# A change to a kernel

A Trainium2 kernel in raw Bass. Each change is traced through the code before it is run; then its result is given, and at the end why.

## The inputs

From the reference program:

~~~python
kernel_name = 'mk_perceiver_d2_seqx_r4_d91a01'
~~~

The reference program's inputs, by name, type and shape:

~~~text
x: float32 [2, 64, 256]
ctx_2048: float32 [2, 1024, 512]
L0_xattn_Wq: float32 [256, 1024]
L0_xattn_Wkv: float32 [512, 2048]
L0_xattn_null_kv: float32 [2, 64]
L0_xattn_Wout: float32 [1024, 256]
L0_xattn_ln_scale: float32 [256]
L0_xattn_ln_bias: float32 [256]
L0_attn_Wq: float32 [256, 256]
L0_attn_Wk: float32 [256, 256]
L0_attn_Wv: float32 [256, 256]
L0_attn_Wo: float32 [256, 256]
L0_attn_bo: float32 [256]
L0_attn_ln_g: float32 [256]
L0_attn_ln_b: float32 [256]
L0_attn_q_gamma: float32 [64]
L0_attn_k_gamma: float32 [64]
L0_ffn_gate_w1: float32 [256, 256]
L0_ffn_gate_b1: float32 [256]
L0_ffn_gate_w2: float32 [8, 256]
L0_ffn_gate_b2: float32 [8]
L0_ffn_W1: float32 [1024, 256]
L0_ffn_b1: float32 [1024]
L0_ffn_W2: float32 [256, 1024]
L0_ffn_b2: float32 [256]
L0_ffn_TW1: float32 [8, 1024, 256]
L0_ffn_Tb1: float32 [8, 1024]
L0_ffn_TW2: float32 [8, 256, 1024]
L0_ffn_Tb2: float32 [8, 256]
L1_xattn_w_qkv: float32 [768, 256]
L1_xattn_w_proj: float32 [256, 256]
L1_xattn_b_proj: float32 [256]
L1_attn_norm_w: float32 [256]
L1_attn_in_w: float32 [1288, 256]
L1_attn_conv_w: float32 [768, 4]
L1_attn_conv_b: float32 [768]
L1_attn_dt_bias: float32 [8]
L1_attn_A_log: float32 [8]
L1_attn_D_param: float32 [8]
L1_attn_gnorm_w: float32 [512]
L1_attn_out_w: float32 [256, 512]
L1_attn_scorer_w1: float32 [64, 256]
L1_attn_scorer_w2: float32 [1, 64]
L1_attn_summ_w: float32 [64, 256]
L1_attn_q_w: float32 [64, 256]
L1_attn_k_w: float32 [64, 64]
L1_attn_v_w: float32 [256, 64]
L1_attn_gate_w: float32 [256, 512]
L1_ffn_W1: float32 [8, 256, 1024]
L1_ffn_b1: float32 [8, 1024]
L1_ffn_W2: float32 [8, 1024, 256]
L1_ffn_b2: float32 [8, 256]
L1_ffn_Wr: float32 [256, 8]
L1_ffn_br: float32 [8]
~~~

## The kernel

This version passes the check below. Parts that the changes do not touch are left out, as marked.

~~~python
from contextlib import ExitStack
import concourse.bass as bass
import numpy as np
from concourse import mybir
ALU = mybir.AluOpType
ACT = mybir.ActivationFunctionType
F32 = mybir.dt.float32
F32R = mybir.dt.float32r
AX_X = mybir.AxisListType.X
P = 128
B, NQ, DIM = 2, 64, 256
TOK = B * NQ
NCTX, CTX = 1024, 512
KT = DIM // P
# ... lines 15 to 18 left out
PAIRS = H0 // 2
HA = 4
F, E = 1024, 8
FT = F // P
H1, DH1 = 16, 16
DIN, DST, NH, HD = 512, 128, 8, 64
CONV, TAPS = DIN + 2 * DST, 4
CHT = CONV // P
XST = DIN // P
# ... lines 28 to 34 stand in the diff
UNIT = 2048
TERMS = ((0, 0), (0, 1), (1, 0))
UNITS = (["wq", "wk0", "wk1", "wv0", "wv1", "wout", "att", "f1b"] + [f"f1e{e}" for e in range(E)]
         + ["f2b"] + [f"f2e{e}" for e in range(E)] + ["xat", "mb1", "mb2", "mb3"]
         + [f"m1e{e}" for e in range(E)] + [f"m2e{e}" for e in range(E)])
SPLIT = [u for u in UNITS if u[:3] in ("f1e", "f2b", "f2e", "m1e", "m2e")]
RELEASE = {u: n + 1 for n, u in enumerate([u for u in UNITS if u not in SPLIT])}
HALF, SLOTS = UNIT // 2, 4
# ... lines 43 to 87 left out
NCONST = _lay(CONST, [("ident", P), ("neghalf", 1), ("ones", P), ("same", P), ("causal", P), ("tie", P), ("neg", P),
                      ("hmask", 8), ("dec", E), ("fold", NQ), ("headof", 2), ("sum4", 2 * 32),
                      ("ownhead", 32)])
NCOLS = _lay(COLS, [("gate_b1", KT), ("conv_w", CHT * TAPS), ("conv_b", CHT), ("nk", 1), ("gw2", KT * E),
                    ("wr", KT * E), ("D", DIN // P), ("gnorm_w", DIN // P)])
NVECS = _lay(VECS, [("ln_scale", DIM), ("ln_bias", DIM), ("ln_g", DIM), ("ln_b", DIM), ("bo", DIM),
                    ("qk_gamma", 2 * DH0), ("gate_b2", E), ("nv", DH0), ("b_proj", DIM), ("norm_w", DIM),
                    ("dt_bias", NH), ("A_log", NH), ("sw2", SD), ("br", E)])
BIAS1, BIAS2 = (0, F), (F, F + DIM)
BIAS_AT = (0, 32, 64)
NROWS = F + DIM
# ... lines 99 to 109 left out
def plan_places():
    last, plan = {}, []
    def put(unit, place, after=None):
        need = []
        before = last.get(place)
        if before in SPLIT:
# ... lines 116 to 128 left out
    for n, unit in enumerate(units[:freed]):
        place = cycle[n % len(cycle)]
        put(unit, place, after="wout" if n < len(cycle) else None)
    for n in range(NC):
        put(units[freed + n], NR + NA + NB + n, after="xat")
    for n, unit in enumerate(units[freed + NC:]):
# ... lines 135 to 137 left out
PLACE = {unit: place for unit, place, _ in PLAN}
LANDED = {unit: 16 * sum(1 for _, q, _ in PLAN[:n + 1] if q == place) for n, (unit, place, _) in enumerate(PLAN)}
def bc(ap, axis, n):
    shape = list(ap.shape)
    shape.insert(axis, n)
    return ap.unsqueeze(axis).to_broadcast(shape)
def cut(base, at, *free):
    n = 1
    for f in free:
        n *= f
    ap = base[:, at:at + n]
    if len(free) == 1:
        return ap
    axes = "abcd"[:len(free)]
    return ap.rearrange(f"p ({' '.join(axes)}) -> p {' '.join(axes)}", **dict(zip(axes, free)))
ONCE = {
# ... lines 154 to 169 stand in the diff
        def sb(name, *free):
            return stack.enter_context(nc.sbuf_tensor(name, [P, *free], F32))
        names = {}
        def ev(name):
            if name not in names:
                names[name] = stack.enter_context(nc.semaphore(name))
            return names[name]
        ticked = {kind: [] for kind in ONCE}
        def made(name):
            kind = next(k for k, results in ONCE.items() if name in results)
            return ev(kind), ONCE[kind].index(name) + 1
        def tick(name):
            kind = next(k for k, results in ONCE.items() if name in results)
            ticked[kind].append(name)
            assert ticked[kind] == ONCE[kind][:len(ticked[kind])], "ONCE is not in the program's order"
            return ev(kind), 1
# ... lines 186 to 203 left out
        pbuf = sb("pbuf", 4 * 1152)
        work = sb("work", PAIRS * TOK)
# ... lines 206 to 208 left out
        BR = stack.enter_context(nc.sbuf_tensor("bias_rows", [P, NROWS + P], F32R))
# ... lines 210 to 212 left out
        xT = sb("xT", KT, TOK)
        vsb = sb("vsb", DIM)
        small = sb("small", 320)
        def c_(name):
            return const[:, CONST[name][0]:CONST[name][1]]
# ... lines 218 to 229 left out
        ident = c_("ident")
        cw = p_("conv_w").rearrange("p (t k) -> p t k", t=CHT)
        W = [stack.enter_context(nc.psum_tensor(f"W{n}", [P, 1024], F32)) for n in range(4)]
        def bank(n):
            return W[n // 2][:, 512 * (n % 2):512 * (n % 2) + 512]
        st6, mv = cut(small, 0, 6), cut(small, 6, 2)
        ve, rstd = cut(small, 8, 1), cut(small, 9, 1)
        ve2, rstd2 = cut(small, 300, 2), cut(small, 302, 2)
        mx = cut(small, 10, 2)
        zs = cut(small, 12, 2)
        stat = cut(small, 16, ROWT, 2)
        null_s = cut(small, 48, B * PAIRS)
        negm = cut(small, 64, B * PAIRS)
        rinv0, w_null = cut(small, 80, ROWT), cut(small, 96, ROWT)
        ssq, rqk = cut(small, 112, 8), cut(small, 120, 8)
        smax, ssum, srec = cut(small, 128, 4), cut(small, 132, 4), cut(small, 136, 4)
        hmean = cut(small, 140, KT, B)
        gmix = cut(small, 144, B, E)
        selfmax = cut(small, 176, B * PAIRS)
        z1 = cut(small, 192, B * PAIRS, 2)
        z1s, rinv1 = cut(small, 224, B * PAIRS), cut(small, 240, B * PAIRS)
# ... lines 251 to 257 stand in the diff
        hmask = cut(small, 310, 2)
        top = scr[:, UNIT:]
        op = [cut(top, 1024 * n, CT, 4, NQ) for n in range(2)]
        oT0 = cut(top, 2048, PAIRS, TOK)
        probs0 = cut(pbuf, 0, 2, NCTX)
        stage = [cut(top, 3072, CHUNK), cut(pbuf, 2048, CHUNK)] \
            + [cut(fixed, PLACE["wv0"] * UNIT + n * CHUNK, CHUNK) for n in range(2)] \
            + [cut(pbuf, 3072, CHUNK), cut(work, 0, CHUNK)]
        QF = cut(work, 0, PAIRS, TOK)
        NVL = cut(vsb, 0, 2, DH0)
        DW = [cut(hn, P * n, 2, NQ) for n in range(2)]
        gatew = cut(pbuf, 4096, KT, DIM)
# ... lines 270 to 276 left out
        U = cut(work, 0, F)
        HG, HM = cut(pbuf, 0, KT, TOK), cut(pbuf, 256, KT, B * E)
        G3T = BR[:, NROWS:]
        rows_raw = cut(pbuf, 2048, NROWS)
        G3, M3 = cut(pbuf, 1024, 96), cut(pbuf, 1024, 64)
        gtok, mask = G3[:, 0:E + 1], M3[:, 0:E]
        def w_slot(part, p):
            n = p % SLOTS
            return WH[:, n, :] if part == 0 else (WL01[:, n, :] if n < 2 else WL23[:, n - 2, :])
# ... lines 286 to 292 left out
        ROWSUM = [cut(work, 512 * i, 4, B, NQ) for i in range(KT)]
        RB, OT1 = cut(xn, 0, KT, TOK), cut(hn, 0, KT, TOK)
        probs1 = cut(pbuf, 0, 4, 1152)
        XP, C1 = cut(scr, 0, CHT - XST, B, PAD), cut(scr, 832, XST, TOK)
        XC, TH = cut(scr, 1600, CHT, TOK), cut(scr, 2368, CHT, TOK)
        ZS, ZT = cut(scr, 3136, DIN), cut(scr, 3648, DIN)
        DTX = cut(scr, 4672, DIN)
        EX, MT = cut(pbuf, 0, NH, TOK), cut(pbuf, 1024, NH, TOK)
        YA, YSQ = cut(pbuf, 2048, XST, TOK), cut(scr, 3648, XST, TOK)
# ... lines 302 to 310 stand in the diff
            uses67 += [("op_sb", CT * g + c) for c in range(CT)] + [("oT_sb", g)]
        def bank67(kind, n):
            return bank(6 + uses67.index((kind, n)) % 2)
        def q_keys(j, b):
            return W[QK_SET[j]][:, :].rearrange("p (h c b q) -> p c h b q", h=2, c=CT, b=B)[:, :, :, b, :]
        def q_raw(j):
            at = PLACE["wq" if j < PAIRS // 2 else "wk0"] * UNIT + (j % (PAIRS // 2)) * CT * P
            return cut(fixed, at, CT, 2, NQ)
        def q_split(part, j):
            return QP[part][:, :, j, :].rearrange("p c (h q) -> p c h q", h=2)
        def chunk_of(n, part):
            k = n % 4
            return CXT[part][:, k, :] if n % 8 < 4 else CXN[part][:, 2 * k:2 * k + 2, :]
# ... lines 324 to 336 left out
        def _(sync):
            sync.dma_start(x[:, :], x_in).then_inc(ev("x_in"), 16)
            first = CONST["ones"][0]
# ... lines 340 to 347 left out
            def load_keys(half, done):
                part = slice(half * HALF, (half + 1) * HALF)
                sync.dma_start(unit("wk0")[:, part], units_in[UNITS.index("wk0")][:, part]).then_inc(ev(done), 16)
# ... lines 351 to 359 left out
            for n in range(3, len(PLAN)):
# ... lines 361 to 369 left out
                if PLAN[n][0] == "xat":
                    sync.wait_ge(ev("y_ps"), 1)
                    for at in BIAS_AT[0:2]:
                        for raw, (lo, hi) in ((work, BIAS1), (xn, BIAS2)):
# ... lines 374 to 379 left out
        def _(pool):
# ... lines 381 to 387 left out
            def keep_w(part, p):
                if part == 0:
# ... lines 390 to 399 left out
            for n in range(N_RSQRT):
# ... lines 401 to 403 left out
                pool.tensor_tensor(dst, src, c_("neghalf").to_broadcast([P, wide]), ALU.pow)\
# ... lines 405 to 425 left out
                if n == 8:
                    pool.memset(M3, 0.0).then_inc(ev("m3_zero"), 1)
# ... lines 428 to 430 left out
                if n == 6:
# ... lines 432 to 438 left out
                    for n, (raw, (lo, hi)) in enumerate(((work, BIAS1), (xn, BIAS2))):
                        for m, at in enumerate(BIAS_AT[0:2]):
# ... lines 441 to 455 left out
        def _(act):
            turned = [0]
            def keep_xT(ps):
                turned[0] += 1
                act.wait_ge(ev("xT_ps"), turned[0])
                act.copy(xT[:, :, :], ps[:, 0:DIM].rearrange("p (k t) -> p k t", k=KT)).then_inc(ev("xT_sb"), 1)
            def keep_w_hi(u, halves=(0, 1)):
                for p in [half_of(u, n) for n in halves]:
                    act.wait_ge(ev(f"place{PLACE[u]}"), LANDED[u])
                    act.wait_ge(ev(slot_free(p)[0]), slot_free(p)[1])
                    act.copy(w_slot(0, p), half_in(p)).then_inc(ev(hi_done(p)[0]), 1)
# ... lines 467 to 479 left out
            def keep_hi(n):
# ... lines 481 to 485 left out
                act.copy(chunk_of(n, 0), stage_of(n)).then_inc(ev("ctx_hi"), 1)
# ... lines 487 to 490 left out
            def keep_q(j):
                act.wait_ge(ev("qp_ps"), j + 1)
                act.copy(q_raw(j), q_keys(j, 1)).then_inc(ev("q_raw"), 1)
                act.copy(q_split(0, j), q_keys(j, 0)).then_inc(ev("qh_sb"), 1)
            def keep_first_q():
                act.wait_ge(ev("qp_ps"), 1)
                act.copy(q_split(0, 0), q_keys(0, 0)).then_inc(ev("qh_sb"), 1)
# ... lines 498 to 500 left out
                act.copy(q_raw(0), q_keys(0, 1)).then_inc(ev("q_raw"), 1)
            def keep_q_hi(j):
                act.wait_ge(ev("sim_done"), j + 1)
                act.wait_ge(ev("q_raw"), j + 1)
                act.copy(q_split(0, j), q_raw(j)).then_inc(ev("qh_sb"), 1)
# ... lines 506 to 519 left out
            def softmax0(r):
# ... lines 521 to 523 left out
                act.activation(probs0[:, r % 2, :], W[r % 2][:, :], ACT.Exp, bias=negm[:, r:r + 1],
                               accum_out=stat[:, r, 1:2]).then_inc(ev("exp_done"), 1)
# ... lines 526 to 550 left out
            keep_xT(bank(1))
# ... lines 552 to 554 left out
            act.copy(QR, bank(3)[:, 0:DIM]).then_inc(*tick("qr_sb"))
            act.activation(SQ[:, 1], bank(3)[:, 0:DIM], ACT.Square).then_inc(*tick("sqq_ready"))
            act.wait_ge(*made("vA_ps"))
            act.copy(vsb[:, :], bank(6)[:, 0:DIM])
            act.copy(VSW, bank(7)[:, 0:DIM]).then_inc(ev("v_sb"), 1)
            act.wait_ge(*made("qTA_ps"))
            act.copy(QKT[:, 0:2], bank(4)[:, 0:DIM].rearrange("p (t m) -> p t m", t=2)).then_inc(*tick("qTA_sb"))
            act.wait_ge(*made("kTA_ps"))
            act.copy(QKT[:, 2:4], bank(5)[:, 0:DIM].rearrange("p (t m) -> p t m", t=2)).then_inc(*tick("kTA_sb"))
            act.wait_ge(*made("simA_max"))
            act.activation(SA, SA, ACT.Exp, scale=DH0 ** -0.5).then_inc(*tick("simA_exp"))
            keep_w_hi("f1e0", [0])
            act.wait_ge(*made("ptA_ps"))
            act.copy(PTA, bank(5)[:, 0:DIM].rearrange("p (t m) -> p t m", t=2)).then_inc(*tick("ptA_sb"))
            keep_xT(bank(0))
            keep_w_hi("f1e0", [1])
            keep_xT(bank(0))
# ... lines 572 to 574 left out
            for o in range(KT):
                act.activation(HG[:, o, :], bank(1)[:, o * P:(o + 1) * P], ACT.Relu, bias=p_("gate_b1")[:, o:o + 1])\
# ... lines 577 to 579 left out
            for e in range(E):
                for b in range(B):
                    act.mul(XS[0][:, e, :, b * NQ:(b + 1) * NQ], xT[:, :, b * NQ:(b + 1) * NQ], gmix[:, b, e:e + 1])\
# ... lines 583 to 585 left out
                if e == 2:
                    act.wait_ge(ev("gT_ps"), 1)
                    act.copy(G3T[0:96, :], bank(3)[0:96, 0:TOK]).then_inc(*tick("gT_sb"))
# ... lines 589 to 594 left out
            for k in range(KT):
                w = unit("xat")[:, k * 768:k * 768 + 512].rearrange("p (j d) -> p j d", d=32)
                ins = act.copy(WDUP[:, k].rearrange("p n m (j u d) -> p (n m j) u d", j=2, u=2), bc(w, 2, 2))
            ins.then_inc(*tick("xat_dup"))
            act.activation(z1[:, 0, 0:1], c_("neghalf"), ACT.Exp)
            keep_xT(bank(4))
            act.wait_ge(*made("k1_ps"))
            act.copy(K1, bank(7).rearrange("p (m t) -> p m t", m=4)).then_inc(*tick("k1_sb"))
            def keep_own(b, jp):
# ... lines 604 to 607 left out
                act.copy(SELF[:, b].rearrange("p (m j) q -> p m j q", j=2)[:, :, jp, :],
# ... lines 609 to 613 left out
            for r in range(ROWT + 2):
                if r >= 2:
                    q = r - 2
                    for n, (t, bk) in enumerate(((0, 4), (6, 7))):
# ... lines 618 to 620 left out
                        act.copy(PT1[q % 2][:, t:t + 3, :], bank(bk)[:, 0:3 * P].rearrange("p (t m) -> p t m", t=3))\
                            .then_inc(ev("pt1_sbA"), 1)
                if r < ROWT:
# ... lines 624 to 628 left out
                    act.activation(probs1[:, r % 4, 0:NCTX], W[r % 2][:, :], ACT.Exp, bias=negm[:, m:m + 1],
                                   accum_out=z1[:, m, 0:1])
                    if r == 1:
                        act.wait_ge(ev("self_sb"), 4)
                    act.activation(probs1[:, r % 4, NCTX + NQ * b:NCTX + NQ * (b + 1)], SELF[:, b, j, :], ACT.Exp,
                                   bias=negm[:, m:m + 1], accum_out=z1[:, m, 1:2]).then_inc(ev("exp1_done"), 1)
                    if r == 0:
                        act.wait_ge(*made("v1_ps"))
                        act.copy(vsb[:, :], bank(4)[:, 0:DIM]).then_inc(ev("v_sb"), 1)
                        keep_own(1, 0)
            for i in range(KT):
                act.wait_ge(*made(f"rb{i}_ps"))
                act.copy(RB[:, i, :], bank(RB_BANK[i])[:, 0:TOK]).then_inc(*tick(f"rb{i}_sb"))
            act.activation(expA, v_("A_log"), ACT.Exp).then_inc(*tick("expA"))
            for i in range(CHT - XST):
                for k in range(TAPS):
                    act.mul(DIAG[:, i, k, :], ident, cw[:, XST + i, k:k + 1])
                act.mul(DIAG[:, i, TAPS, :], ident, p_("conv_b")[:, XST + i:XST + i + 1])
            for t in range(XST):
                ins = act.mul(DIAG_D[:, t, :], ident, p_("D")[:, t:t + 1])
            ins.then_inc(*tick("diag_ready"))
            keep_xT(bank(0))
            act.wait_ge(*made("dtn_ready"))
            act.activation(dte, dtn, ACT.Exp).then_inc(*tick("dte"))
            act.wait_ge(*made("dte"))
            act.activation(dte, dte, ACT.Ln, bias=1.0).then_inc(*tick("dtl"))
            for t in (2, 3):
                act.wait_ge(ev("raw_ps"), t + 2)
                act.activation(C1[:, t, :], bank(RAW_BANK[t])[:, 0:TOK], ACT.Identity, bias=p_("conv_b")[:, t:t + 1],
                               scale=cw[:, t, TAPS - 1:TAPS]).then_inc(ev("tap3"), 1)
            act.activation(spare, c_("neghalf"), ACT.Exp)
            act.wait_ge(*made("cums_ps"))
            act.copy(cums, bank(4)[:, 0:NH]).then_inc(*tick("cums"))
            act.wait_ge(*made("cums"))
            def decays(hf):
                act.wait_ge(*made(f"decay{hf}_ps"))
                for h in range(4 * hf, 4 * hf + 4):
                    ex = act.activation(EX[:, h, :], W[1][:, h * TOK:(h + 1) * TOK], ACT.Exp, bias=cums[:, h:h + 1])
                ex.then_inc(*tick(f"ex{hf}_ready"))
            def conv_tanh(pair):
                act.wait_ge(ev("conv_done"), pair + 1)
                act.activation(TH[:, 2 * pair:2 * pair + 2, :], C1[:, 2 * pair:2 * pair + 2, :], ACT.Tanh, scale=0.5)\
# ... lines 671 to 674 left out
            act.wait_ge(*made("conv45_ps"))
            act.activation(TH[:, XST:, :], bank(5)[:, 0:2 * TOK].rearrange("p (t m) -> p t m", t=2), ACT.Tanh, scale=0.5)\
                .then_inc(*tick("th45"))
            conv_tanh(1)
            act.wait_ge(*made("z_ps"))
            act.activation(ZT, bank(4), ACT.Tanh, scale=0.5).then_inc(*tick("z_tanh"))
            for hf in range(2):
                act.wait_ge(*made(f"ya{hf}_ready"))
# ... lines 683 to 715 stand in the diff
            hidden(1, ACT.Gelu, "m2e1")
            keep_w_hi("m2e1", [1])
            for e in range(2, E):
                keep_w_hi(f"m2e{e}")
        @block.vector
        def _(dve):
            steps, asked, given = [0], [0], [0]
            def step(ins):
                steps[0] += 1
                ins.then_inc(ev("vector_step"), 1)
                dve.wait_ge(ev("vector_step"), steps[0])
# ... lines 727 to 784 left out
            def softmax0(r):
                dve.wait_ge(ev("sim_done"), r + 1)
                step(dve.tensor_reduce(mx[:, r % 2:r % 2 + 1], W[r % 2][:, :], AX_X, ALU.max))
# ... lines 788 to 802 left out
            def null_probs(g):
# ... lines 804 to 808 left out
                dve.tensor_tensor(DW[g % 2], bc(c_("fold"), 1, 2), bc(w_null[:, 2 * g:2 * g + 2], 2, NQ), ALU.mult)\
# ... lines 810 to 814 left out
            for r in range(ROWT + 1):
# ... lines 816 to 822 left out
                if r == 2:
                    dve.wait_ge(ev("vecs_in"), 16)
                    dve.tensor_tensor(NVL, bc(v_("nv"), 1, 2), bc(c_("headof"), 2, DH0), ALU.mult).then_inc(*tick("nv_ready"))
# ... lines 826 to 855 left out
            step(dve.tensor_reduce(ssq[:, 0:HA], SQ[:, 0].rearrange("p (h d) -> p h d", h=HA), AX_X, ALU.add))
# ... lines 857 to 862 left out
            step(dve.tensor_reduce(ssq[:, HA:], SQ[:, 1].rearrange("p (h d) -> p h d", h=HA), AX_X, ALU.add))
            rsqrt(dve.tensor_scalar(ssq[:, HA:], ssq[:, HA:], 1.0 / DH0, 1e-16, ALU.mult, ALU.max))
            dve.wait_ge(*made("simA_ps"))
            for m in range(2):
                ins = dve.tensor_reduce(smax[:, 2 * m:2 * m + 2], bank(m)[:, 0:2 * NQ].rearrange("p (i q) -> p i q", i=2),
                                        AX_X, ALU.max)
# ... lines 869 to 906 left out
                    step(dve.tensor_copy(gtok[:, E:E + 1], c_("ones")[:, 0:1]))
# ... lines 908 to 943 left out
            def spread_sums(i):
                inverse = rinv1.rearrange(of_half, b=B, i=KT)[:, i]
                dve.tensor_tensor(ROWSUM[i], bc(inverse, 3, NQ), bc(bc(c_("fold"), 1, B), 1, 4), ALU.mult)\
# ... lines 947 to 952 left out
            for r in range(ROWT + 4):
# ... lines 954 to 964 left out
                if r < ROWT:
                    m = (r % 2) * PAIRS + r // 2
                    dve.wait_ge(ev("sim1_done"), r + 1)
                    step(dve.tensor_reduce(mx[:, r % 2:r % 2 + 1], W[r % 2][:, :], AX_X, ALU.max))
                    if r < B:
# ... lines 970 to 972 left out
                        dve.tensor_reduce(top_of[:, :, 0], own[0], AX_X, ALU.max).then_inc(ev("own_max"), 1)
                        dve.wait_ge(ev("self_sb"), (1, 3)[r])
                        step(dve.tensor_reduce(top_of[:, :, 1], own[1], AX_X, ALU.max))
# ... lines 976 to 1040 left out
            dve.wait_ge(*made("dtl"))
# ... lines 1042 to 1057 left out
            dve.wait_ge(*made("th45"))
# ... lines 1059 to 1062 left out
            def heads_of(pair):
# ... lines 1064 to 1069 left out
                dve.wait_ge(*made("G_ps"))
# ... lines 1071 to 1074 left out
            dve.wait_ge(*made("z_tanh"))
# ... lines 1076 to 1082 left out
            dve.wait_ge(*made("ssq_ps"))
            rsqrt(dve.tensor_scalar(ve, bank(1)[:, 0:1], 1.0 / DIN, 1e-5, ALU.mult, ALU.add))
            dve.wait_ge(*made("y_tok_ps"))
            give(dve.tensor_scalar(xn[:, :], bank(2)[:, 0:DIM], rstd, None, ALU.mult))
            dve.wait_ge(ev("xn_ready"), given[0])
            step(dve.tensor_tensor(x[:, :], x[:, :], xn[:, :], ALU.add))
            dve.wait_ge(*made("sc_ps"))
# ... lines 1090 to 1126 stand in the diff
            dve.wait_ge(*made("hn_hi"))
            dve.tensor_tensor(HNS[1], hn[:, :], f32(HNS[0]), ALU.subtract).then_inc(*tick("hn_lo"))
            dve.wait_ge(*made("route_ps"))
            step(dve.tensor_tensor(rl, bank(1)[:, 0:E], v_("br"), ALU.add))
            step(dve.tensor_reduce(rmax, rl, AX_X, ALU.max))
            step(dve.scalar_tensor_tensor(out=req, in0=rl, scalar=rmax, in1=c_("dec"), op0=ALU.is_equal, op1=ALU.mult))
            step(dve.tensor_reduce(rsel, req, AX_X, ALU.max))
            dve.wait_ge(ev("m3_zero"), 1)
            dve.tensor_scalar(M3.rearrange("p (n e) -> p n e", n=2)[:, :, 0:E], bc(req, 1, 2), rsel, None, ALU.is_equal)\
                .then_inc(*tick("mask_ready"))
            dve.wait_ge(*made("mask_ready"))
            for hf in range(2):
                dve.tensor_tensor(DM.rearrange("p (e t) -> p e t", e=E)[:, 4 * hf:4 * hf + 4], bc(ident, 1, 4),
                                  bc(mask[:, 4 * hf:4 * hf + 4], 2, TOK), ALU.mult).then_inc(ev("dm_ready"), 1)
            dve.tensor_scalar(rneg, rmax, -1.0, None, ALU.mult).then_inc(*tick("rneg"))
            for n, (hf, k) in enumerate(QUARTERS):
                dve.wait_ge(ev("xm_ps"), XM_AT[1][n] + 1)
                dve.tensor_copy(XS[1][:, 4 * hf:4 * hf + 4, k, :],
                                bank(XM_BANK[XM_AT[1][n]]).rearrange("p (e t) -> p e t", e=4)).then_inc(ev("xl_sb"), 1)
            dve.wait_ge(*made("rz"))
            step(dve.reciprocal(gate, rz))
# ... lines 1148 to 1166 left out
        def _(pe):
# ... lines 1168 to 1170 left out
            def stay_warm(n, times):
                for _ in range(times):
                    pe.matmul(bank(n)[:, 0:P], ident, ident, start=True, stop=True)
# ... lines 1174 to 1177 left out
            def turn_x(dst, src, let_go=False):
                taken[0] += 1
                pe.wait_ge(ev("xn_ready"), taken[0])
                mm = pe.transpose(dst[:, 0:P], src[:, 0:P], ident)
                if let_go:
                    mm.then_inc(ev("units_used"), 1)
                kept_turned(pe.transpose(dst[:, P:2 * P], src[:, P:2 * P], ident))
            pe.wait_ge(ev("warm_in"), 1)
            for _ in range(8):
# ... lines 1187 to 1189 left out
            stay_warm(0, 3)
            wq = unit("wq").rearrange("p (k n) -> p k n", k=KT)
            need("wq")
            for j in range(PAIRS):
                for k in range(KT):
                    mm = pe.matmul(W[3][:, j * P:(j + 1) * P], wq[:, k, j * P:(j + 1) * P], xT[:, k, :],
# ... lines 1196 to 1220 left out
            def sim(r):
# ... lines 1222 to 1227 left out
                for c in range(CT):
                    if j == 0:
                        pe.wait_ge(ev("ctx_lo"), 8 * b + c + 1)
                    for n, (a, z) in enumerate(TERMS):
# ... lines 1232 to 1236 left out
            def turn_probs(r):
                pe.wait_ge(ev("probs_ready"), r + 1)
                for c in range(2):
# ... lines 1240 to 1244 left out
                    for t in range(4):
                        mm = pe.transpose(bank(4 + c)[:, t * P:(t + 1) * P],
                                          probs0[:, r % 2, (4 * c + t) * P:(4 * c + t + 1) * P], ident)
# ... lines 1248 to 1254 left out
            def attend(g):
# ... lines 1256 to 1261 left out
                for c in range(CT):
                    ps = free67("op_sb", CT * g + c)[:, 0:2 * P]
                    for t in range(KEYT):
                        for n, (a, z) in enumerate(TERMS):
# ... lines 1266 to 1448 left out
            for e in range(E):
# ... lines 1450 to 1458 left out
                if e == 0:
                    pe.wait_ge(ev("gtok_ready"), 1)
                    pe.transpose(bank(3)[0:96, 0:P], G3, ident).then_inc(ev("gT_ps"), 1)
# ... lines 1462 to 1537 left out
            def turn1(r):
                pe.wait_ge(ev("exp1_done"), r + 1)
                for c in range(3):
# ... lines 1541 to 1546 left out
                    for t in range(3):
                        mm = pe.transpose(bank((4, 5, 7)[c])[:, t * P:(t + 1) * P],
                                          probs1[:, r % 4, (3 * c + t) * P:(3 * c + t + 1) * P], ident)
# ... lines 1550 to 1563 left out
            sum4 = c_("sum4").rearrange("p (h m) -> p h m", h=2)
            def spread_rows(i):
                pe.wait_ge(*made(f"sums{i}_ready"))
                for jj in range(4):
                    mm = pe.matmul(bank(RB_BANK[i])[32 * jj:32 * jj + 32, 0:TOK], c_("ownhead"),
# ... lines 1569 to 1589 left out
            for n, k in enumerate((1, 0)):
# ... lines 1591 to 1593 left out
            for n in range(2):
                pe.matmul(bank(2 + n), ident, bc(c_("neg"), 1, 4), start=True, stop=False, skip_group_check=True)
            stay_warm(6, 5)
# ... lines 1597 to 1605 left out
            for k in range(KT):
                mm = pe.matmul(bank(4)[:, 0:NH], xT[:, k, :], wd[:, k, :], start=(k == 0), stop=(k == KT - 1))
            mm.then_inc(*tick("dt_ps"))
            def raw(t, dst):
                for k in range(KT):
                    mm = pe.matmul(dst, wx[:, k, t * P:(t + 1) * P], xT[:, k, :], start=(k == 0), stop=(k == KT - 1))
# ... lines 1612 to 1617 left out
            pe.matmul(bank(4)[:, 0:NH], c_("causal"), dtAn, start=True, stop=True).then_inc(*tick("cums_ps"))
            for h in range(NH):
                mm = pe.matmul(W[1][:, h * TOK:(h + 1) * TOK], dtA[:, h:h + 1].to_broadcast([P, P]), c_("causal"), start=False,
# ... lines 1621 to 1627 left out
            for i in range(CHT - XST):
                dst = bank(5)[:, i * P:(i + 1) * P]
                pe.matmul(dst, DIAG[:, i, TAPS, :], c_("ones"), start=True, stop=False)
                for k in range(TAPS):
                    mm = pe.matmul(dst, DIAG[:, i, k, :], XP[:, i, :, k:k + NQ], start=False, stop=(k == TAPS - 1))
            mm.then_inc(*tick("conv45_ps"))
            def turn_xs(pair):
                pe.wait_ge(*made(f"xc{pair}"))
                for n in range(2):
                    mm = pe.transpose(bank(XS_BANK[pair])[:, n * P:(n + 1) * P], XC[:, 2 * pair + n, :], ident)
                mm.then_inc(*tick(f"xs{pair}_ps"))
            def gates(tiles):
                for t in tiles:
                    for k in range(KT):
                        mm = pe.matmul(bank(4)[:, t * P:(t + 1) * P], wz[:, k, t * P:(t + 1) * P], xT[:, k, :],
# ... lines 1643 to 1645 left out
            pe.wait_ge(*made("cums"))
            gates((0, 1))
            pe.wait_ge(*made("xc45"))
            pe.matmul(bank(5)[:, 2 * P:3 * P], XC[:, 4, :], XC[:, 5, :], start=True, stop=True).then_inc(*tick("G_ps"))
            turn_xs(1)
            gates((2, 3)).then_inc(*tick("z_ps"))
# ... lines 1652 to 1664 left out
            def squares(tiles):
                for t in tiles:
                    mm = pe.matmul(bank(1)[:, 0:1], YSQ[:, t, :], c_("ones")[:, 0:1], start=(t == 0), stop=(t == XST - 1))
                return mm
            stay_warm(3, 2)
# ... lines 1670 to 1672 left out
            pe.wait_ge(*made("ysq0_ready"))
# ... lines 1674 to 1676 left out
            pe.wait_ge(*made("ysq1_ready"))
            squares((2, 3)).then_inc(*tick("ssq_ps"))
            mixed(3).then_inc(*tick("y_tok_ps"))
            stay_warm(3, 5)
# ... lines 1681 to 1684 left out
            kw = w3[0:SD, 384:448]
            vw = w3[0:SD, 448:704]
            gw2 = w3[:, 704:1728].rearrange("p (k n) -> p k n", k=4)
            for k in range(KT):
                mm = pe.matmul(bank(1)[:, 0:SD], xT[:, k, :], sw1[:, k, :], start=(k == 0), stop=(k == KT - 1))
            mm.then_inc(*tick("sc_ps"))
            for n, w in enumerate((summ, qw)):
                for k in range(KT):
# ... lines 1693 to 1724 stand in the diff
            for k in range(KT):
                mm = pe.matmul(bank(1)[:, 0:E], xT[:, k, :], wr[:, k, :], start=(k == 0), stop=(k == KT - 1))
# ... lines 1727 to 1742 stand in the diff
                    pe.wait_ge(ev("xl_sb"), 2 * (e // 4 + 1))
                if e == E - 1:
                    pe.wait_ge(ev("rows2_split"), 2)
                if e < E - 1:
                    layer1(f"m1e{e}", e)
                else:
                    last_of_layer1(f"m1e{e}", 1, G3T[0:64, :])
            pe.matmul(bank(0)[:, 0:DIM], G3T[0:64, :], BR[0:64, F:NROWS], start=True, stop=True)\
# ... lines 1751 to 1764 left out
def _lay_units(i):
# ... lines 1766 to 1768 left out
    u = {"wq": [(i["L0_xattn_Wq"], P)], "wk0": [(wk[:512], P)], "wk1": [(wk[512:], P)],
# ... lines 1770 to 1775 left out
         "mb3": [(i["L1_attn_scorer_w1"].T, P), (i["L1_attn_summ_w"].T, P), (i["L1_attn_q_w"].T, P),
                 (i["L1_attn_k_w"].T, SD), (i["L1_attn_v_w"].T, SD), (i["L1_attn_gate_w"].T, P)]}
# ... lines 1778 to 1783 left out
def _lay_constants():
    t = np.arange(P)
    same = (t[:, None] // NQ == t[None, :] // NQ)
    causal = same & (t[:, None] <= t[None, :])
    c = {"ident": np.eye(P), "ones": np.ones((P, P)), "same": same, "causal": causal,
         "tie": same & (t[:, None] < t[None, :]), "neg": np.where(causal, 0.0, -1e30),
# ... lines 1790 to 1795 left out
def kernel(**inputs):
# ... lines 1797 to 1800 left out
    c = {"gate_b1": _columns(i["L0_ffn_gate_b1"]), "conv_w": _columns(i["L1_attn_conv_w"]),
         "conv_b": _columns(i["L1_attn_conv_b"]), "nk": np.concatenate([nk, nk]),
         "gw2": _columns(i["L0_ffn_gate_w2"].T), "wr": _columns(i["L1_ffn_Wr"]),
# ... lines 1804 to 1832 left out
~~~

## The check

Each version is built for the chip and then run in the instruction-level simulator with its race detector on. The run must end, and the outputs must be finite and agree with the reference within bounds. A version can fail by a data race, a semaphore race, a deadlock, NaN or inf, wrong values, a read of memory that it has not written, or a refusal by the build. The simulator fills memory that was never written with NaN and refuses most reads of bytes that still belong to an earlier tile. The race detector takes semaphore waits and drains, with what follows from them, as order. Queue order serves between TensorE's matmuls and transposes, except in the row-tile case below; on another engine it does not order a compute instruction's write after an earlier compute instruction's read, whatever the distance. It also counts as data races, when nothing orders them, two engines on one PSUM bank and 32-partition quadrant, reads included; two matmuls from different row tiles of one tiling mode into one bank and quadrant; and two Pool instructions in which different Q7 cores both read or both write the same 16 partitions, the cores being counted from each operand's start partition. A wait on an engine's compute instruction covers its earlier compute instructions. Most reads of SBUF or PSUM bytes last written under another tensor's name are refused, padding included.

## Change 1, to the kernel above

~~~diff
--- before.py
+++ after.py
@@ -28,7 +28,7 @@
 PAD = NQ + TAPS - 1
 POOL, SD, RETDIM = 50, 64, 16
 QUARTERS = [(hf, k) for hf in range(2) for k in range(KT)]
-XM = [(part, hf, k) for hf in range(2) for part in range(2) for k in range(KT)]
+XM = [(part, hf, k) for hf in range(2) for k in range(KT) for part in (1, 0)]
 XM_BANK = (1, 7, 2, 3, 6, 0, 1, 7)
 XM_AT = [[XM.index((part, hf, k)) for hf, k in QUARTERS] for part in range(2)]
 GIVEN_MOE = 7
@@ -154,16 +154,16 @@
     "tensor_made": [
         "null_ps", "out0_ps", "kA_ps", "qA_ps", "vA_ps", "qTA_ps", "kTA_ps", "simA_ps", "ptA_ps", "outA_ps", "gh_ps", "g_ps",
         "q1_ps", "k1_ps", "v1_ps", "rb0_ps", "rb1_ps", "o1T1_ps", "o1T0_ps", "out1_ps", "dt_ps", "cums_ps", "decay0_ps", "decay1_ps",
-        "conv45_ps", "xs0_ps", "G_ps", "xs1_ps", "z_ps", "ym0_ps", "ym1_ps", "ssq_ps", "y_tok_ps", "sc_ps", "pq_ps", "km_ps", "vm_ps", "lg_ps",
-        "scT_ps", "rank_ps", "pmT_ps", "retT_ps", "ret_ps", "gate_ps", "route_ps", "maskT_ps"],
+        "conv45_ps", "xs0_ps", "G_ps", "xs1_ps", "z_ps", "ym0_ps", "ym1_ps", "ssq_ps", "y_tok_ps", "sc_ps", "pq_ps", "scT_ps", "km_ps", "vmT_ps",
+        "rank_ps", "lg_ps", "vm_ps", "vg_ps", "pmT_ps", "gate_ps", "ret_ps", "route_ps", "maskT_ps"],
     "scalar_made": [
         "sqk_ready", "qr_sb", "sqq_ready", "qTA_sb", "kTA_sb", "simA_exp", "ptA_sb", "gT_sb", "xat_dup", "k1_sb", "rb0_sb", "rb1_sb", "expA", "diag_ready", "dte",
-        "dtl", "cums", "ex0_ready", "ex1_ready", "th45", "z_tanh", "ysq0_ready", "ysq1_ready", "pq_sb", "sct", "km_sb",
-        "vm_sb", "pm_exp", "pmT_sb", "retT_sb", "gate_tanh", "hn_hi", "rz", "maskT_sb"],
+        "dtl", "cums", "ex0_ready", "ex1_ready", "th45", "z_tanh", "ysq0_ready", "ysq1_ready", "sct", "pq_sb", "km_sb", "vmT_sb",
+        "vm_sb", "pm_exp", "vg_sb", "pmT_sb", "gate_tanh", "hn_hi", "maskT_sb", "rz"],
     "vector_made": [
         "null_sb", "nv_ready", "kn_ready", "simA_max", "probsA", "hm_ready", "gT_lo", "sums0_ready", "sums1_ready", "o1_ready1", "o1_ready0",
         "dtn_ready", "xp_sb", "dtA_ready", "xc0", "xc45", "xc1", "M0_ready", "M1_ready", "ya0_ready", "ya1_ready", "scz", "scb_ready",
-        "cmp_ready", "lmax", "pm_ready", "hn_lo", "mask_ready", "rneg"],
+        "cmp_ready", "tie_ready", "lmax", "pm_ready", "hn_lo", "mask_ready", "rneg"],
 }
 def perceiver_kernel(nc, x_in, ctx_in, ctxT_in, units_in, const_in, cols_in, vecs_in, rows_in, gate_in, out):
     with ExitStack() as stack:
@@ -251,7 +251,7 @@
         dta, dtm, dtn, dte = (cut(small, 256 + 8 * n, NH) for n in range(4))
         dt, expA, dtA, dtAn = (cut(small, 128 + 8 * n, NH) for n in range(4))
         dneg, cums = cut(small, 160, NH), cut(small, 168, NH)
-        scz, sct, score, msum, mtrue, cnt, rm = (cut(small, 288 + n, 1) for n in range(7))
+        scz, _, _, msum, mtrue, cnt, rm = (cut(small, 288 + n, 1) for n in range(7))
         lmax, zsum, zrec = (cut(small, 297 + n, 1) for n in range(3))
         rl, req = (cut(small, 176 + 8 * n, E) for n in range(2))
         rmax, rsel, rneg, rz, gate = (cut(small, 304 + n, 1) for n in range(5))
@@ -302,9 +302,9 @@
         DIAG_D, DIAG = cut(pbuf, 2560, XST, P), cut(pbuf, 3072, CHT - XST, TAPS + 1, P)
         spare = cut(small, 312, 1)
         PQ, KM, VM = cut(pbuf, 3072, 2, TOK), cut(pbuf, 3328, TOK), cut(pbuf, 3456, DIM)
-        SCB, SCT, CMP, CMP2, KEEP, KEEPS = (cut(pbuf, 3712 + P * n, P) for n in range(6))
+        SCB, SCT, CMP, CMP2, ABOVE, KEEPS = (cut(pbuf, 3712 + P * n, P) for n in range(6))
+        VMT, VG, OWN = cut(pbuf, 0, KT, TOK), cut(pbuf, 256, DIM), cut(pbuf, 512, P)
         LG, PEN, PM, PMT = (cut(work, P * n, P) for n in range(4))
-        RET, RETT = cut(work, 512, DIM), cut(work, 768, KT, TOK)
         GTH, G1 = cut(scr, 832, DIM), cut(scr, 1088, DIM)
         uses67 = []
         for g in range(GROUPS):
@@ -683,33 +683,40 @@
                 act.activation(YSQ[:, 2 * hf:2 * hf + 2, :], YA[:, 2 * hf:2 * hf + 2, :], ACT.Square)\
                     .then_inc(*tick(f"ysq{hf}_ready"))
             keep_xT(bank(0))
+            act.wait_ge(*made("scz"))
+            act.activation(SCT, scz.to_broadcast([P, P]), ACT.Tanh, scale=0.5).then_inc(*tick("sct"))
             act.wait_ge(*made("pq_ps"))
             act.copy(PQ[0:SD], bank(2)[0:SD, 0:2 * TOK].rearrange("p (n t) -> p n t", n=2)).then_inc(*tick("pq_sb"))
-            act.wait_ge(*made("scz"))
-            act.activation(sct, scz, ACT.Tanh, scale=0.5).then_inc(*tick("sct"))
             act.wait_ge(*made("km_ps"))
             act.copy(KM[0:SD, :], bank(3)[0:SD, 0:TOK]).then_inc(*tick("km_sb"))
+            act.wait_ge(*made("vmT_ps"))
+            act.copy(VMT, bank(4)[:, 0:DIM].rearrange("p (k t) -> p k t", k=KT)).then_inc(*tick("vmT_sb"))
             act.wait_ge(*made("vm_ps"))
-            act.copy(VM, bank(4)[:, 0:DIM]).then_inc(*tick("vm_sb"))
+            act.copy(VM, bank(0)[:, 0:DIM]).then_inc(*tick("vm_sb"))
             act.wait_ge(*made("lmax"))
             act.activation(PM, LG, ACT.Exp, bias=lmax, accum_out=zsum).then_inc(*tick("pm_exp"))
+            act.wait_ge(*made("vg_ps"))
+            act.copy(VG, bank(4)[:, DIM:2 * DIM]).then_inc(*tick("vg_sb"))
             act.wait_ge(*made("pmT_ps"))
-            act.copy(PMT, bank(0)[:, 0:P]).then_inc(*tick("pmT_sb"))
-            act.wait_ge(*made("retT_ps"))
-            act.copy(RETT, bank(3)[:, 0:DIM].rearrange("p (k t) -> p k t", k=KT)).then_inc(*tick("retT_sb"))
+            act.copy(PMT, bank(3)[:, 0:P]).then_inc(*tick("pmT_sb"))
             act.wait_ge(*made("gate_ps"))
             act.activation(GTH, bank(6)[:, 0:DIM], ACT.Tanh, scale=0.5).then_inc(*tick("gate_tanh"))
-            keep_xT(bank(0))
             act.wait_ge(ev("xn_ready"), GIVEN_MOE)
             act.copy(HNS[0], hn[:, :]).then_inc(*tick("hn_hi"))
-            act.wait_ge(*made("rneg"))
-            act.activation(rl, rl, ACT.Exp, bias=rneg, accum_out=rz).then_inc(*tick("rz"))
-            act.wait_ge(*made("maskT_ps"))
-            act.copy(G3T[0:64, :], bank(0)[0:64, 0:TOK]).then_inc(*tick("maskT_sb"))
-            for n, (hf, k) in enumerate(QUARTERS):
+            keep_xT(bank(0))
+            def keep_masked_hi(n):
+                hf, k = QUARTERS[n]
                 act.wait_ge(ev("xm_ps"), XM_AT[0][n] + 1)
                 act.copy(XS[0][:, 4 * hf:4 * hf + 4, k, :], bank(XM_BANK[XM_AT[0][n]]).rearrange("p (e t) -> p e t", e=4))\
                     .then_inc(ev("xh_sb"), 1)
+            for n in range(2):
+                keep_masked_hi(n)
+            act.wait_ge(*made("maskT_ps"))
+            act.copy(G3T[0:64, :], bank(5)[0:64, 0:TOK]).then_inc(*tick("maskT_sb"))
+            for n in range(2, 4):
+                keep_masked_hi(n)
+            act.wait_ge(*made("rneg"))
+            act.activation(rl, rl, ACT.Exp, bias=rneg, accum_out=rz).then_inc(*tick("rz"))
             for e in range(2, E):
                 keep_w_hi(f"m1e{e}")
             keep_w_hi("m2e0")
@@ -1090,37 +1097,34 @@
             dve.scalar_tensor_tensor(out=SCB[:, 0:SD], in0=bank(1)[:, 0:SD], scalar=0.0, in1=v_("sw2"), op0=ALU.max,
                                      op1=ALU.mult, accum_out=scz).then_inc(*tick("scz"))
             dve.wait_ge(*made("sct"))
-            step(dve.tensor_scalar(score, sct, 0.5, 0.5, ALU.mult, ALU.add))
-            dve.tensor_scalar(SCB, c_("ones"), score, None, ALU.mult).then_inc(*tick("scb_ready"))
+            dve.tensor_scalar(SCB, SCT, 0.5, 0.5, ALU.mult, ALU.add).then_inc(*tick("scb_ready"))
+            dve.wait_ge(*made("scb_ready"))
             dve.wait_ge(*made("scT_ps"))
-            step(dve.tensor_copy(SCT, bank(7)[:, 0:P]))
-            dve.scalar_tensor_tensor(out=CMP, in0=SCT, scalar=score, in1=c_("same"), op0=ALU.is_lt, op1=ALU.mult)
-            step(dve.scalar_tensor_tensor(out=CMP2, in0=SCT, scalar=score, in1=c_("tie"), op0=ALU.is_equal,
-                                          op1=ALU.mult))
-            dve.tensor_tensor(CMP, CMP, CMP2, ALU.add).then_inc(*tick("cmp_ready"))
-            step(dve.tensor_tensor_reduce(out=KEEP, in0=SCT, in1=c_("same"), scale=1.0, scalar=0.0, op0=ALU.mult,
-                                          op1=ALU.add, accum_out=msum))
+            score, others = SCB[:, 0:1], bank(7)[:, 0:P]
+            dve.scalar_tensor_tensor(out=CMP, in0=others, scalar=score, in1=c_("same"), op0=ALU.is_lt, op1=ALU.mult)\
+                .then_inc(*tick("cmp_ready"))
+            dve.scalar_tensor_tensor(out=CMP2, in0=others, scalar=score, in1=c_("tie"), op0=ALU.is_equal,
+                                     op1=ALU.mult).then_inc(*tick("tie_ready"))
+            step(dve.scalar_tensor_tensor(out=ABOVE, in0=others, scalar=0.5, in1=c_("same"), op0=ALU.is_gt, op1=ALU.mult))
+            dve.wait_ge(*made("rank_ps"))
+            step(dve.scalar_tensor_tensor(out=KEEPS, in0=bank(1)[:, 0:P], scalar=float(POOL), in1=ABOVE,
+                                          op0=ALU.is_lt, op1=ALU.mult, accum_out=cnt))
+            step(dve.tensor_scalar(PEN, KEEPS, -1.0, 1e9, ALU.add, ALU.mult))
+            dve.wait_ge(*made("lg_ps"))
+            step(dve.scalar_tensor_tensor(out=LG, in0=bank(5)[:, 0:P], scalar=RETDIM ** -0.5, in1=PEN, op0=ALU.mult,
+                                          op1=ALU.add))
+            dve.tensor_reduce(lmax, LG, AX_X, ALU.max, negate=True).then_inc(*tick("lmax"))
+            step(dve.scalar_tensor_tensor(out=OWN, in0=others, scalar=1.0, in1=c_("same"), op0=ALU.mult, op1=ALU.mult,
+                                          accum_out=msum))
             step(dve.tensor_scalar(mtrue, msum, 1.0 / NQ, 0.3, ALU.mult, ALU.is_gt))
-            dve.wait_ge(*made("rank_ps"))
-            step(dve.scalar_tensor_tensor(out=KEEP, in0=bank(1)[:, 0:P], scalar=float(POOL), in1=c_("same"),
-                                          op0=ALU.is_lt, op1=ALU.mult))
-            step(dve.scalar_tensor_tensor(out=KEEPS, in0=SCT, scalar=0.5, in1=KEEP, op0=ALU.is_gt, op1=ALU.mult,
-                                          accum_out=cnt))
-            dve.tensor_scalar(PEN, KEEPS, -1.0, 1e9, ALU.add, ALU.mult)
-            dve.wait_ge(*made("lg_ps"))
-            step(dve.scalar_tensor_tensor(out=LG, in0=bank(5)[:, 0:P], scalar=RETDIM ** -0.5, in1=KEEPS, op0=ALU.mult,
-                                          op1=ALU.mult))
-            step(dve.tensor_tensor(LG, LG, PEN, ALU.add))
-            dve.tensor_reduce(lmax, LG, AX_X, ALU.max, negate=True).then_inc(*tick("lmax"))
-            step(dve.scalar_tensor_tensor(out=rm, in0=cnt, scalar=0.0, in1=mtrue, op0=ALU.is_gt, op1=ALU.mult))
-            step(dve.tensor_scalar(rm, rm, 0.5, None, ALU.mult))
             dve.wait_ge(*made("pm_exp"))
             step(dve.reciprocal(zrec, zsum))
             dve.tensor_scalar(PM, PM, zrec, None, ALU.mult).then_inc(*tick("pm_ready"))
+            step(dve.scalar_tensor_tensor(out=rm, in0=cnt, scalar=0.0, in1=mtrue, op0=ALU.is_gt, op1=ALU.mult))
+            step(dve.tensor_scalar(rm, rm, 0.5, None, ALU.mult))
             dve.wait_ge(*made("ret_ps"))
-            step(dve.tensor_copy(RET, bank(2)[:, 0:DIM]))
             dve.wait_ge(*made("gate_tanh"))
-            step(dve.scalar_tensor_tensor(out=G1, in0=GTH, scalar=1.0, in1=RET, op0=ALU.add, op1=ALU.mult))
+            step(dve.scalar_tensor_tensor(out=G1, in0=GTH, scalar=1.0, in1=bank(2)[:, 0:DIM], op0=ALU.add, op1=ALU.mult))
             step(dve.scalar_tensor_tensor(out=x[:, :], in0=G1, scalar=rm, in1=x[:, :], op0=ALU.mult, op1=ALU.add))
             give(norm(x[:, :], hn[:, :], 1e-5))
             assert given[0] == GIVEN_MOE
@@ -1693,32 +1697,34 @@
                     mm = pe.matmul(bank(2)[0:SD, n * P:(n + 1) * P], w[:, k, :], xT[:, k, :],
                                    start=(k == 0), stop=(k == KT - 1))
             mm.then_inc(*tick("pq_ps"))
-            for k in range(KT):
-                pe.matmul(bank(6)[:, 0:DIM], xT[:, k, :], gw2[:, k, :], start=(k == 0), stop=False)
+            pe.matmul(bank(6)[:, 0:DIM], xT[:, 0, :], gw2[:, 0, :], start=True, stop=False)
+            pe.wait_ge(*made("scb_ready"))
+            pe.transpose(bank(7)[:, 0:P], SCB, ident).then_inc(*tick("scT_ps"))
             pe.wait_ge(*made("pq_sb"))
             pe.matmul(bank(3)[0:SD, 0:P], kw, PQ[0:SD, 0, :], start=True, stop=True).then_inc(*tick("km_ps"))
-            pe.matmul(bank(4)[:, 0:DIM], PQ[0:SD, 0, :], vw, start=True, stop=True).then_inc(*tick("vm_ps"))
+            for k in range(KT):
+                mm = pe.matmul(bank(4)[:, k * P:(k + 1) * P], vw[:, k * P:(k + 1) * P], PQ[0:SD, 0, :], start=True, stop=True)
+            mm.then_inc(*tick("vmT_ps"))
+            pe.wait_ge(*made("cmp_ready"))
+            pe.matmul(bank(1)[:, 0:P], c_("ones"), CMP, start=True, stop=False)
+            pe.wait_ge(*made("tie_ready"))
+            pe.matmul(bank(1)[:, 0:P], c_("ones"), CMP2, start=False, stop=True).then_inc(*tick("rank_ps"))
             pe.wait_ge(*made("km_sb"))
             pe.matmul(bank(5)[:, 0:P], PQ[0:SD, 1, :], KM[0:SD, :], start=True, stop=True).then_inc(*tick("lg_ps"))
-            stay_warm(7, 2)
-            pe.wait_ge(*made("scb_ready"))
-            pe.transpose(bank(7)[:, 0:P], SCB, ident).then_inc(*tick("scT_ps"))
-            stay_warm(0, 5)
-            pe.wait_ge(*made("cmp_ready"))
-            pe.matmul(bank(1)[:, 0:P], c_("ones"), CMP, start=True, stop=True).then_inc(*tick("rank_ps"))
-            stay_warm(3, 10)
+            pe.matmul(bank(0)[:, 0:DIM], PQ[0:SD, 0, :], vw, start=True, stop=True).then_inc(*tick("vm_ps"))
+            pe.wait_ge(*made("vmT_sb"))
+            for k in range(KT):
+                mm = pe.matmul(bank(4)[:, DIM:2 * DIM], VMT[:, k, :], gw2[:, 2 + k, :], start=(k == 0), stop=(k == KT - 1))
+            mm.then_inc(*tick("vg_ps"))
+            pe.matmul(bank(6)[:, 0:DIM], xT[:, 1, :], gw2[:, 1, :], start=False, stop=False)
+            stay_warm(7, 1)
             pe.wait_ge(*made("pm_ready"))
-            pe.transpose(bank(0)[:, 0:P], PM, ident).then_inc(*tick("pmT_ps"))
+            pe.transpose(bank(3)[:, 0:P], PM, ident).then_inc(*tick("pmT_ps"))
             pe.wait_ge(*made("pmT_sb"))
+            pe.wait_ge(*made("vg_sb"))
+            pe.matmul(bank(6)[:, 0:DIM], PMT, VG, start=False, stop=True).then_inc(*tick("gate_ps"))
             pe.wait_ge(*made("vm_sb"))
-            for k in range(KT):
-                mm = pe.matmul(bank(3)[:, k * P:(k + 1) * P], VM[:, k * P:(k + 1) * P], PMT, start=True, stop=True)
-            mm.then_inc(*tick("retT_ps"))
             pe.matmul(bank(2)[:, 0:DIM], PMT, VM, start=True, stop=True).then_inc(*tick("ret_ps"))
-            pe.wait_ge(*made("retT_sb"))
-            for k in range(KT):
-                mm = pe.matmul(bank(6)[:, 0:DIM], RETT[:, k, :], gw2[:, 2 + k, :], start=False, stop=(k == 1))
-            mm.then_inc(*tick("gate_ps"))
             stay_warm(5, 14)
             turn_x(bank(0), hn, let_go=True)
             wr = p_("wr").rearrange("p (k e) -> p k e", k=KT)
@@ -1727,16 +1733,15 @@
             mm.then_inc(*tick("route_ps"))
             stay_warm(4, 5)
             pe.wait_ge(*made("mask_ready"))
-            pe.transpose(bank(0)[0:64, 0:P], M3, ident).then_inc(*tick("maskT_ps"))
+            pe.transpose(bank(5)[0:64, 0:P], M3, ident).then_inc(*tick("maskT_ps"))
             pe.wait_ge(*made("hn_lo"))
             for n, (part, hf, k) in enumerate(XM):
                 pe.wait_ge(ev("dm_ready"), hf + 1)
-                if XM_BANK[n] == 0:
-                    pe.wait_ge(*made("maskT_sb"))
                 if n >= 6:
-                    pe.wait_ge(ev("xh_sb"), n - 5)
+                    pe.wait_ge(ev(("xl_sb", "xh_sb")[n % 2]), 1)
                 pe.matmul(bank(XM_BANK[n]), HNS[part][:, k * P:(k + 1) * P], DM[:, hf * 512:(hf + 1) * 512],
                           start=True, stop=True).then_inc(ev("xm_ps"), 1)
+            pe.wait_ge(*made("maskT_sb"))
             for e in range(E):
                 if e % 4 == 0:
                     pe.wait_ge(ev("xh_sb"), 2 * (e // 4 + 1))
~~~

### Trace

1. The hunks in order.
   - `XM` becomes ordered by hf, then k, then part (1, 0). `XM_BANK` stays `(1, 7, 2, 3, 6, 0, 1, 7)`.
   - `ONCE` gains vmT_ps, vg_ps, vmT_sb, vg_sb and tie_ready, and loses retT_ps, retT_sb and the old order.
   - `small` loses sct and score. `pbuf` gains VMT (0..256), VG (256..512) and OWN (512..640), ABOVE replaces KEEP, and RET and RETT leave `work`.
   - ACT: the Tanh writes SCT directly. New copies are VMT from bank 4, VM from bank 0, VG from bank 4's upper half and PMT from bank 3. hn_hi moves before keep_xT, and maskT (now bank 5) and rz move.
   - DVE: scores are read straight from bank 7 as `others`. The rank is split into two matmuls, and msum is computed after lmax.
   - PE: the order is new and scT moves early. The warm-ups in banks 7, 0 and 3 go, and `stay_warm(7, 1)` is placed before the pm_ready wait. The gate uses VG.
   - PE at the end: maskT goes to bank 5 and XM waits alternate between xl_sb and xh_sb.

2. Do the ticks match `ONCE`?
   - PE ticks sc, pq, scT, km, vmT, rank, lg, vm, vg, pmT, gate, ret, route, maskT: the list exactly.
   - ACT ticks sct, pq_sb, km_sb, vmT_sb, vm_sb, pm_exp, vg_sb, pmT_sb, gate_tanh, hn_hi, maskT_sb, rz: equal.
   - DVE ticks scz, scb_ready, cmp_ready, tie_ready, lmax, pm_ready, hn_lo, mask_ready, rneg: equal. The assert in `tick` holds.

3. XM by hand.
   - The list runs (1,0,0), (0,0,0), (1,0,1), (0,0,1), (1,1,0), (0,1,0), (1,1,1), (0,1,1). So XM_AT[1] = [0,2,4,6] and XM_AT[0] = [1,3,5,7].
   - n=0 writes bank 1, which DVE empties first. n=6 reuses bank 1 and waits for xl_sb ≥ 1.
   - n=1 writes bank 7, which ACT empties first. n=7 reuses bank 7 and waits for xh_sb ≥ 1. Both waits name the right reader.
   - n=5 takes bank 0, last read by the final keep_xT; the printed tail has route_ps and mask_ready in between, and route consumes that xT. maskT no longer sits there, so dropping the `XM_BANK[n] == 0` wait loses nothing.

4. Could the tail lock up? ACT's keep_masked_hi(0) needs xm_ps ≥ 2, which PE reaches after mask_ready and hn_lo. Neither needs ACT beyond hn_hi and xT. DVE's first xl copy needs xm_ps ≥ 1, so n=6 is released. The rz ACTIVATE needs only rneg, and DVE asks for rz only after the xl copies. No cycle here.

5. Could the middle lock up? PE: scb_ready needs sct, which needs scz. km_sb and vmT_sb need only PE results. ACT waits for lmax after vm_ps; DVE's lmax needs rank_ps and lg_ps, both issued before vm_ps. vg_ps is issued before PE waits for pm_ready. gate_ps needs pmT_sb and vg_sb, both ahead of gate_tanh. It advances.

6. Banks 1, 3, 4, 5 and 6.
   - Bank 1: scz has been read before cmp_ready, so the rank matmul may overwrite it. The second rank matmul has start=False on the same columns and adds.
   - Bank 4: vg's start=True clears bits in the whole 2 KiB bank, as the Trainium skill's PSUM page states, but keeps data. VMT has already been copied, because PE waits for vmT_sb.
   - Bank 3: pmT follows km_sb. Bank 5: stay_warm(5, 14) follows pm_ready, so lg has been read.
   - Bank 6: the gate group starts once, and no other matmul writes bank 6 before its stop.

7. Bank 7. Question: who reads `others` late, and what does PE write there?
   - `others` is `bank(7)[:, 0:P]`. DVE reads it for CMP, for CMP2, for ABOVE, and again in `dve.scalar_tensor_tensor(out=OWN, in0=others, ...)`, placed after the lmax tick.
   - The old code copied it into SBUF with `step(dve.tensor_copy(SCT, bank(7)[:, 0:P]))` and ran `stay_warm(7, 2)` before the transpose. The new code has no copy.
   - PE's new line `stay_warm(7, 1)` issues `pe.matmul(bank(7)[:, 0:P], ident, ident, start=True, stop=True)`: same bank, same columns, all four quadrants.

8. What orders that warm-up after the OWN read?
   - PE's waits between scT_ps and `stay_warm(7, 1)` are pq_sb, cmp_ready, tie_ready, km_sb and vmT_sb.
   - tie_ready covers DVE through CMP2 only. pq_sb, km_sb and vmT_sb are ACT ticks; ACT before vmT_sb has waited on scz and on PE results, nothing of DVE beyond scz among these lines.
   - The wait that would cover OWN, `pe.wait_ge(*made("pm_ready"))`, stands after the warm-up.

9. What orders it the other way, the warm-up before the read? DVE's last waits on PE ahead of OWN are rank_ps and lg_ps, both on PE instructions earlier than the warm-up. The warm-up carries no increment. So nothing orders the two either way, and ABOVE is equally uncovered.

10. Timing does not rescue it. After lg_ps PE has only vm, two vg matmuls and one gate matmul before the warm-up. DVE has the LG step and the lmax reduce before OWN. The Trainium skill's PSUM page says the hardware does not arbitrate between TensorE and VectorE on one bank and quadrant. If the identity lands first, msum counts one per row instead of the scores' sum, so mtrue would compare 1/64 with 0.3 and give 0.

11. Remaining operands. Each new DVE instruction has at most one PSUM tensor input. VMT, VG and OWN lie in `pbuf`, under its own name, and are written before they are read. LG without the KEEPS factor still leaves dropped keys near -1e9, so the values there hold.

12. Weighing: order lists, tail and other banks close. The warm-up in bank 7 against the OWN (and ABOVE) reads is unordered on every schedule, so a race is forecast as the first failure. Wrong values would be a possible consequence, met behind it.

Verdict before the run: it fails with a data race (chance of passing: 4 in 100).

### Result

The version failed with a data race.

~~~text
PsumBankConflict: PSUM bank conflict (core 0): PE WRITE(W3) and the earlier DVE READ(W3) both use PSUM bank 7, partitions 0-31, and nothing orders them: the earlier instruction is DVE instruction #386 and engine PE is only synchronized with DVE instructions through #385.
Prior Instruction I-2039 : DVE TensorScalarPtr out=[dt.float32@pbuf_set+4224:[[4608, 128], [1, 128]]] in=[dt.float32@W3_set+512:[[1024, 128], [1, 128]], 0.5, dt.float32@const_set+257:[[947, 128], [1, 128]]] op0=AluOpType.is_gt reverse0=False op1=AluOpType.mult reverse1=False apply_transpose=False is_tensor_scalar_addr=False is_scalar_tensor_tensor=True is_tensor_tensor_scan=False negate_second_output=False  update:S[vector_step]++1
Current Instruction I-5098 :  PE Matmult out=[dt.float32@W3_set+512:[[1024, 128], [1, 128]]] in=[dt.float32@const_set:[[947, 128], [1, 128]], dt.float32@const_set:[[947, 128], [1, 128]]] start_tensor_calc=True stop_tensor_calc=True tile_size=(128, 128) tile_position=(0, 0) 
~~~

## Trying a fix

Steps 7 to 9 found it. DVE #386 is the ABOVE read (`pbuf` 4224, `is_gt` 0.5), and PE is covered only through #385, CMP2. The bank 7 write is `stay_warm(7, 1)`. It needs a bank already drained: bank 3, after km_sb, keeps its place.

~~~diff
--- before.py
+++ after.py
@@ -1718,5 +1718,5 @@
             mm.then_inc(*tick("vg_ps"))
             pe.matmul(bank(6)[:, 0:DIM], xT[:, 1, :], gw2[:, 1, :], start=False, stop=False)
-            stay_warm(7, 1)
+            stay_warm(3, 1)
             pe.wait_ge(*made("pm_ready"))
             pe.transpose(bank(3)[:, 0:P], PM, ident).then_inc(*tick("pmT_ps"))
~~~

PE has waited for km_sb, so ACT has emptied bank 3. The next writer there is the pmT transpose, also PE and with the same full tile, and bank 7 is not written again until the masked products after mask_ready, which cover every read of `others`. No tick or count changes. The remaining risk is a fault behind the first, such as the earlier hn_hi copy or the reordered masked products meeting left-out lines. Chance of passing: 87 in 100.

The patched version passed the check.

The run confirms that with the warm-up in bank 3 the race is gone and no other fault shows in this check; the patched version was not run on a chip. The patch cures the fault: PE no longer writes bank 7 while `others` is read. It adds no wait and gives up nothing of the change. Placing `stay_warm(7, 1)` after the `pm_ready` wait would also order it, since `pm_ready` follows the OWN read on DVE.

## Why change 1 failed

The rule comes from the check: PE and DVE may not use one PSUM bank and quadrant unordered, reads included. In the kernel before the change, `step(dve.tensor_copy(SCT, bank(7)[:, 0:P]))` moved the scores to SBUF, and `stay_warm(7, 2)` stood before the transpose.

A chip has the same hazard. The Trainium skill's PSUM page says such an overlap raises `PSUM_COLLISION` and mostly corrupts the read. An identity landing before OWN would also replace the scores. Whether the timing meets on a chip is not run.

The trace in hindsight. Steps 7 to 9 decided it, and they hold. The message names the ABOVE read; the trace put OWN first and called ABOVE "equally uncovered", by the same waits. The patched version's pass settles, for this check, the doubts closed in steps 2 to 6 and 11: tick order, XM banks, possible lock-ups, the other banks, and the values without the KEEPS factor. Step 10's corrupted msum is arithmetically right, 1/64 against 0.3, but not run. Step 11's clearance of `pbuf` does not trace the earlier readers of those bytes, some of them in left-out lines.

To carry over. When a change drops the SBUF copy of a PSUM result and reads the bank repeatedly, list every later TensorE write to that bank in the quadrants read, warm-up matmuls included, and check that a wait placed before each one covers the last read of that result.
